# Startup reordering: load order of constants and weights, packed weight layout, and granularity of the masking handoff

A Trainium2 kernel in raw Bass, reviewed for correctness before it was run.

## The reference

~~~python
import numpy as np
import jax
import jax.numpy as jnp
def _softmax(x, axis=-1):
    return jax.nn.softmax(x, axis=axis)
def _gelu(x):
    return jax.nn.gelu(x, approximate=True)
def _silu(x):
    return jax.nn.silu(x)
def _sigmoid(x):
    return jax.nn.sigmoid(x)
def _layernorm(x, axis=-1, eps=1e-05):
    m = jnp.mean(x, axis=axis, keepdims=True)
    v = jnp.var(x, axis=axis, keepdims=True)
    return (x - m) / jnp.sqrt(v + eps)
def _scatter_add(tgt, idx, src, axis=0):
    return tgt.at[idx].add(src)
def _segment_sum(src, seg, n):
    return jax.ops.segment_sum(src, seg, n)
kernel_name = 'mk_audio_tower_d1_tok_aud1d512_r4_948a04'
def setup_inputs(seed: int=0):
    np.random.seed(seed)
    _w = jnp.asarray
    def _rec_inputs():
        import jax
        import jax.numpy as jnp
        _rk = jax.random.key(seed)
        x = -0.00238186 + 1.00146 * jax.random.normal(jax.random.fold_in(_rk, 1), (64, 5000), jnp.float32)
        return x
    x = _rec_inputs()
    def _L0_tok_setup():
        import jax, jax.numpy as jnp
        import numpy as np
        B, E, G, P = (8, 16, 5000, 128)
        MASK_DENSITY = 0.1
        key = jax.random.key(seed)
        k_x, k_w, k_m = jax.random.split(key, 3)
        x = jax.random.normal(k_x, (B, G), dtype=jnp.float32)
        weight = jax.random.normal(k_w, (E, G, P), dtype=jnp.float32) * 0.01
        bias = jnp.zeros((E, P), dtype=jnp.float32)
        mask = (jax.random.uniform(k_m, (G, P)) < MASK_DENSITY).astype(jnp.float32)
        return {'x': x, 'weight': weight, 'bias': bias, 'mask': mask}
    _L0_tok_all = _L0_tok_setup()
    _L0_tok_in = {k: v for k, v in _L0_tok_all.items() if k in ('weight', 'bias', 'mask')}
    del _L0_tok_all
    def _L0_attn_setup():
        import jax, jax.numpy as jnp
        import numpy as np
        B, S, IN, HID, H, D, FF = (8, 512, 128, 128, 8, 64, 512)
        EPS = 1e-05
        def layer_norm(x, g, b):
            m = jnp.mean(x, axis=-1, keepdims=True)
            v = jnp.mean(jnp.square(x - m), axis=-1, keepdims=True)
            return (x - m) * jax.lax.rsqrt(v + EPS) * g + b
        def delta_rule(q, k, v, beta):
            def step(W, inp):
                qt, kt, vt, bt = inp
                wk = jnp.einsum('bhde,bhe->bhd', W, kt)
                v_new = bt * (vt - wk)
                W = W + jnp.einsum('bhd,bhe->bhde', v_new, kt)
                out = jnp.einsum('bhde,bhe->bhd', W, qt)
                return (W, out)
            bsz = q.shape[1]
            W0 = jnp.zeros((bsz, H, D, D), dtype=q.dtype)
            _, outs = jax.lax.scan(step, W0, (q, k, v, beta))
            return outs
        def fast_ff(x, ln_g, ln_b, slow_w, out_w):
            slen, bsz, _ = x.shape
            h = layer_norm(x, ln_g, ln_b)
            qkvb = jnp.einsum('sbi,oi->sbo', h, slow_w).reshape(slen, bsz, H, 3 * D + 1)
            q, k, v, beta = jnp.split(qkvb, [D, 2 * D, 3 * D], axis=-1)
            q = jax.nn.softmax(q, axis=-1)
            k = jax.nn.softmax(k, axis=-1)
            beta = jax.nn.sigmoid(beta)
            attn = delta_rule(q, k, v, beta)
            o = jnp.einsum('sbd,od->sbo', attn.reshape(slen, bsz, H * D), out_w)
            return x + o
        def ffn(x, ln_g, ln_b, w1, b1, w2, b2):
            h = layer_norm(x, ln_g, ln_b)
            h = jax.nn.relu(jnp.einsum('sbi,fi->sbf', h, w1) + b1)
            return x + jnp.einsum('sbf,of->sbo', h, w2) + b2
        key = jax.random.key(seed)
        ks = jax.random.split(key, 8)
        s = 0.02
        return {'x': jax.random.normal(ks[0], (B, S, IN), jnp.float32), 'ip_w': s * jax.random.normal(ks[1], (HID, IN), jnp.float32), 'ip_b': jnp.zeros((HID,), jnp.float32), 'fw_ln_g': jnp.ones((2, HID), jnp.float32), 'fw_ln_b': jnp.zeros((2, HID), jnp.float32), 'fw_slow_w': s * jax.random.normal(ks[2], (2, H * (3 * D + 1), HID), jnp.float32), 'fw_out_w': s * jax.random.normal(ks[3], (2, HID, H * D), jnp.float32), 'ff_ln_g': jnp.ones((HID,), jnp.float32), 'ff_ln_b': jnp.zeros((HID,), jnp.float32), 'ff_w1': s * jax.random.normal(ks[4], (FF, HID), jnp.float32), 'ff_b1': jnp.zeros((FF,), jnp.float32), 'ff_w2': s * jax.random.normal(ks[5], (HID, FF), jnp.float32), 'ff_b2': jnp.zeros((HID,), jnp.float32)}
    _L0_attn_all = _L0_attn_setup()
    _L0_attn_in = {k: v for k, v in _L0_attn_all.items() if k in ('ip_w', 'ip_b', 'fw_ln_g', 'fw_ln_b', 'fw_slow_w', 'fw_out_w', 'ff_ln_g', 'ff_ln_b', 'ff_w1', 'ff_b1', 'ff_w2', 'ff_b2')}
    del _L0_attn_all
    def _L0_ffn_setup():
        import jax, jax.numpy as jnp
        import numpy as np
        import math
        D_MODEL = 128
        N_EXPERTS = 128
        TOP_K = 8
        N_HEADS = 8
        D_KEYS = 128
        HALF = D_KEYS // 2
        N_BATCH, T_SEQ = (2, 512)
        key = jax.random.key(seed)
        k1, k2, k3, k4, k5, k6 = jax.random.split(key, 6)
        queries = jax.random.normal(k1, (N_BATCH, T_SEQ, D_MODEL), dtype=jnp.float32)
        bound_q = 1.0 / math.sqrt(D_MODEL)
        Wq = jax.random.uniform(k2, (N_HEADS * D_KEYS, D_MODEL), minval=-bound_q, maxval=bound_q, dtype=jnp.float32)
        bq = jax.random.uniform(k3, (N_HEADS * D_KEYS,), minval=-bound_q, maxval=bound_q, dtype=jnp.float32)
        bound_k = 1.0 / math.sqrt(HALF)
        keys = jax.random.uniform(k4, (N_HEADS, 2, N_EXPERTS, HALF), minval=-bound_k, maxval=bound_k, dtype=jnp.float32)
        std = D_MODEL ** (-0.5)
        w_down_embed = std * jax.random.normal(k5, (N_EXPERTS * N_EXPERTS, D_MODEL), dtype=jnp.float32)
        w_up_embed = std * jax.random.normal(k6, (N_EXPERTS * N_EXPERTS, D_MODEL), dtype=jnp.float32)
        return {'queries': queries, 'Wq': Wq, 'bq': bq, 'keys': keys, 'w_down_embed': w_down_embed, 'w_up_embed': w_up_embed}
    _L0_ffn_all = _L0_ffn_setup()
    _L0_ffn_in = {k: v for k, v in _L0_ffn_all.items() if k in ('Wq', 'bq', 'keys', 'w_down_embed', 'w_up_embed')}
    del _L0_ffn_all
    return {'x': x, 'L0_tok_weight': _L0_tok_in['weight'], 'L0_tok_bias': _L0_tok_in['bias'], 'L0_tok_mask': _L0_tok_in['mask'], 'L0_attn_ip_w': _L0_attn_in['ip_w'], 'L0_attn_ip_b': _L0_attn_in['ip_b'], 'L0_attn_fw_ln_g': _L0_attn_in['fw_ln_g'], 'L0_attn_fw_ln_b': _L0_attn_in['fw_ln_b'], 'L0_attn_fw_slow_w': _L0_attn_in['fw_slow_w'], 'L0_attn_fw_out_w': _L0_attn_in['fw_out_w'], 'L0_attn_ff_ln_g': _L0_attn_in['ff_ln_g'], 'L0_attn_ff_ln_b': _L0_attn_in['ff_ln_b'], 'L0_attn_ff_w1': _L0_attn_in['ff_w1'], 'L0_attn_ff_b1': _L0_attn_in['ff_b1'], 'L0_attn_ff_w2': _L0_attn_in['ff_w2'], 'L0_attn_ff_b2': _L0_attn_in['ff_b2'], 'L0_ffn_Wq': _L0_ffn_in['Wq'], 'L0_ffn_bq': _L0_ffn_in['bq'], 'L0_ffn_keys': _L0_ffn_in['keys'], 'L0_ffn_w_down_embed': _L0_ffn_in['w_down_embed'], 'L0_ffn_w_up_embed': _L0_ffn_in['w_up_embed']}
def reference(x, L0_tok_weight, L0_tok_bias, L0_tok_mask, L0_attn_ip_w, L0_attn_ip_b, L0_attn_fw_ln_g, L0_attn_fw_ln_b, L0_attn_fw_slow_w, L0_attn_fw_out_w, L0_attn_ff_ln_g, L0_attn_ff_ln_b, L0_attn_ff_w1, L0_attn_ff_b1, L0_attn_ff_w2, L0_attn_ff_b2, L0_ffn_Wq, L0_ffn_bq, L0_ffn_keys, L0_ffn_w_down_embed, L0_ffn_w_up_embed):
    import jax
    import jax.numpy as jnp
    def _L0_tok_ref(x, weight, bias, mask):
        import jax, jax.numpy as jnp
        import numpy as np
        B, E, G, P = (8, 16, 5000, 128)
        MASK_DENSITY = 0.1
        W = weight * mask[None, :, :]
        out = jnp.einsum('bg,egp->bep', x, W)
        return out + bias[None, :, :]
    def _L0_attn_ref(x, ip_w, ip_b, fw_ln_g, fw_ln_b, fw_slow_w, fw_out_w, ff_ln_g, ff_ln_b, ff_w1, ff_b1, ff_w2, ff_b2):
        import jax, jax.numpy as jnp
        import numpy as np
        B, S, IN, HID, H, D, FF = (8, 512, 128, 128, 8, 64, 512)
        EPS = 1e-05
        def layer_norm(x, g, b):
            m = jnp.mean(x, axis=-1, keepdims=True)
            v = jnp.mean(jnp.square(x - m), axis=-1, keepdims=True)
            return (x - m) * jax.lax.rsqrt(v + EPS) * g + b
        def delta_rule(q, k, v, beta):
            def step(W, inp):
                qt, kt, vt, bt = inp
                wk = jnp.einsum('bhde,bhe->bhd', W, kt)
                v_new = bt * (vt - wk)
                W = W + jnp.einsum('bhd,bhe->bhde', v_new, kt)
                out = jnp.einsum('bhde,bhe->bhd', W, qt)
                return (W, out)
            bsz = q.shape[1]
            W0 = jnp.zeros((bsz, H, D, D), dtype=q.dtype)
            _, outs = jax.lax.scan(step, W0, (q, k, v, beta))
            return outs
        def fast_ff(x, ln_g, ln_b, slow_w, out_w):
            slen, bsz, _ = x.shape
            h = layer_norm(x, ln_g, ln_b)
            qkvb = jnp.einsum('sbi,oi->sbo', h, slow_w).reshape(slen, bsz, H, 3 * D + 1)
            q, k, v, beta = jnp.split(qkvb, [D, 2 * D, 3 * D], axis=-1)
            q = jax.nn.softmax(q, axis=-1)
            k = jax.nn.softmax(k, axis=-1)
            beta = jax.nn.sigmoid(beta)
            attn = delta_rule(q, k, v, beta)
            o = jnp.einsum('sbd,od->sbo', attn.reshape(slen, bsz, H * D), out_w)
            return x + o
        def ffn(x, ln_g, ln_b, w1, b1, w2, b2):
            h = layer_norm(x, ln_g, ln_b)
            h = jax.nn.relu(jnp.einsum('sbi,fi->sbf', h, w1) + b1)
            return x + jnp.einsum('sbf,of->sbo', h, w2) + b2
        out = jnp.einsum('bsi,hi->bsh', x, ip_w) + ip_b
        out = out.transpose(1, 0, 2)
        out = fast_ff(out, fw_ln_g[0], fw_ln_b[0], fw_slow_w[0], fw_out_w[0])
        out = ffn(out, ff_ln_g, ff_ln_b, ff_w1, ff_b1, ff_w2, ff_b2)
        out = fast_ff(out, fw_ln_g[1], fw_ln_b[1], fw_slow_w[1], fw_out_w[1])
        return out.transpose(1, 0, 2)
    def _L0_ffn_ref(queries, Wq, bq, keys, w_down_embed, w_up_embed):
        import jax, jax.numpy as jnp
        import numpy as np
        import math
        D_MODEL = 128
        N_EXPERTS = 128
        TOP_K = 8
        N_HEADS = 8
        D_KEYS = 128
        HALF = D_KEYS // 2
        N_BATCH, T_SEQ = (2, 512)
        N, T, D = queries.shape
        H, E, K = (N_HEADS, N_EXPERTS, TOP_K)
        q_tok = queries.reshape(-1, D)
        qh = q_tok @ Wq.T + bq
        qh = qh.reshape(-1, H, 2, HALF)
        sub_scores = jnp.einsum('nhcf,hcef->nhce', qh, keys)
        s, idx = jax.lax.top_k(sub_scores, K)
        all_scores = (s[:, :, 0, :, None] + s[:, :, 1, None, :]).reshape(-1, H, K * K)
        all_idx = (idx[:, :, 0, :, None] * E + idx[:, :, 1, None, :]).reshape(-1, H, K * K)
        best_s, best_pos = jax.lax.top_k(all_scores, K)
        indices = jnp.take_along_axis(all_idx, best_pos, axis=-1)
        w_down = w_down_embed[indices]
        w_up = w_up_embed[indices]
        x = jnp.einsum('nd,nhkd->nhk', q_tok, w_down)
        x = jax.nn.gelu(x)
        vals = x * jax.nn.softmax(best_s, axis=-1)
        out = jnp.einsum('nhk,nhkd->nd', vals, w_up)
        return out.reshape(N, T, D)
    h = _L0_tok_ref(x, L0_tok_weight, L0_tok_bias, L0_tok_mask)
    h = h + _L0_attn_ref(_layernorm(h, axis=-1), L0_attn_ip_w, L0_attn_ip_b, L0_attn_fw_ln_g, L0_attn_fw_ln_b, L0_attn_fw_slow_w, L0_attn_fw_out_w, L0_attn_ff_ln_g, L0_attn_ff_ln_b, L0_attn_ff_w1, L0_attn_ff_b1, L0_attn_ff_w2, L0_attn_ff_b2)
    h = h + _L0_ffn_ref(_layernorm(h, axis=-1), L0_ffn_Wq, L0_ffn_bq, L0_ffn_keys, L0_ffn_w_down_embed, L0_ffn_w_up_embed)
    return h
_drawn_inputs = setup_inputs
def setup_inputs(seed=0):
    import zlib
    import numpy as np
    out = dict(_drawn_inputs(seed))
    spreads = {'L0_tok_bias': (0.0, 0.1),
     'L0_attn_ip_b': (0.0, 0.1),
     'L0_attn_fw_ln_g': (1.0, 0.6),
     'L0_attn_fw_ln_b': (0.0, 0.577),
     'L0_attn_ff_ln_g': (1.0, 0.2),
     'L0_attn_ff_ln_b': (0.0, 0.1),
     'L0_attn_ff_b1': (0.0, 0.1),
     'L0_attn_ff_b2': (0.0, 0.1)}
    factors = {}
    for name, (base, spread) in spreads.items():
        noise = np.random.default_rng([zlib.crc32(name.encode()), seed]).standard_normal(out[name].shape)
        drawn = base * np.exp(spread * noise) if base else spread * noise
        out[name] = jnp.asarray(drawn.astype(out[name].dtype))
    for name, factor in factors.items():
        out[name] = (out[name] * factor).astype(out[name].dtype)
    return out
~~~

## The kernel before

This version passed the check below.

Parts that the change does not touch are left out, as marked.

~~~python
from contextlib import ExitStack
import numpy as np
import concourse.bass as bass
from concourse import mybir
F32 = mybir.dt.float32
U32 = mybir.dt.uint32
I32 = mybir.dt.int32
ALU = mybir.AluOpType
ACT = mybir.ActivationFunctionType
AX = mybir.AxisListType
B, G = 64, 5000
S, P = 16, 128
H, D = 8, 64
HP = H // 2
FC = 4
K = 8
SLOTS = H * K
TILES = B * S // P
GP = 125
GC = G // GP
CG = 4
WG = GC // CG
RING = 4
EPS = 1e-5
QKV = 3 * H * D + H
OFF = {}
_at = 0
for _name, _n in (("ip", P), ("slow0", QKV), ("slow1", QKV), ("out0", HP * P), ("out1", HP * P),
                  ("w1", FC * P), ("w2", FC * P), ("wq", H * P), ("keys", H * P),
                  ("g0", 1), ("b0", 1), ("g1", 1), ("b1", 1), ("gf", 1), ("bf", 1), ("fb1", FC), ("bq", H)):
    OFF[_name] = _at
    _at += _n
PACKED = _at
(P_U, P_S, P_T2, P_A2, P_T4, P_T4T, P_A4, P_T8T, P_Y, P_W, P_Z) = range(1, 12)
PRODUCTS = 11
(V_T2T, V_U8, V_S, V_A2, V_A4, V_R) = range(1, 7)
MOVED_V = 6
(C_U, C_T2, C_T4, C_T4T, C_T8T, C_Y, C_Z) = range(1, 8)
MOVED_C = 7
NORMS = 5
CHUNKS = 4
CS = SLOTS // CHUNKS
PARTS = 8
SP = SLOTS // PARTS
def build(nc, weight, x_t, mask, packed, bias, rows, fconst, iconst, table, h_dram, out):
    with ExitStack() as ctx:
        def sb(name, shape, dt=F32):
            return ctx.enter_context(nc.sbuf_tensor(name, shape, dt))
        def sem(name):
            return ctx.enter_context(nc.semaphore(name))
        mats = sb("mats", [P, PACKED])
        bias_sb = sb("bias_sb", [P, P])
        rows_sb = sb("rows_sb", [P, 2 * P])
# ... lines 54 to 56 left out
        x_mem = sb("x_mem", [P, GC * B])
        mask_sb, x_sb = mask_mem[0:GP, :], x_mem[0:GP, :]
        ring = sb("ring", [P, RING, S // 2 * CG * P])
        rows_got = ring[:, :, :].rearrange("p r (s n) -> p (r s) n", n=2 * P)
        h_cols = sb("h_cols", [P, 2, 512])
        h_tok = sb("h_tok", [P, TILES, P])
# ... lines 63 to 67 left out
        def mat(name, n, w=P):
            return mats[:, OFF[name] + n * w:OFF[name] + (n + 1) * w]
        stats = sb("stats", [P, 6])
        mv = sb("mv", [P, 2])
# ... lines 72 to 82 left out
        h_s = sb("h_s", [P, P])
        ff = x_mem[:, (H + HP) * P:(H + HP + FC) * P].rearrange("p (n q) -> p n q", n=FC)
        nmax = sb("nmax", [P, 2 * H])
        esum = sb("esum", [P, 2 * H])
# ... lines 87 to 93 left out
        rhs_v = [sb(f"rhs_v{n}", [P, H, D]) for n in range(2)]
        ek_t = h_cols[:, 0, :].rearrange("p (i q) -> p i q", i=HP)
        ekc_t = sb("ekc_t", [P, HP, 2, P])
        eq_t = sb("eq_t", [P, HP, 2, P])
        def halves(name, width=P):
            return [sb(f"{name}{g}", [P, H // 2, width]) for g in range(2)]
# ... lines 100 to 103 left out
        z = y
        o_t = x_mem[:, H * P:H * P + HP * P].rearrange("p (i q) -> p i q", i=HP)
        qh_t = x_mem[:, 0:H * P].rearrange("p (h q) -> p h q", h=H)
        best = sb("best", [P, 2, H, K])
# ... lines 108 to 125 left out
        xd = sb("xd", [P, CS])
        g1, g2 = sb("g1_", [P, CS]), sb("g2_", [P, CS])
        g3, g4 = sb("g3_", [P, CS]), sb("g4_", [P, CS])
        th = sb("th", [P, CS])
        val = sb("val", [P, SLOTS])
        diag = mask_mem[:, CS * P:2 * CS * P].rearrange("p (b s q) -> p b s q", b=2, s=SP)
        cand = mask_mem[:, 2 * CS * P:2 * CS * P + H * K * K].rearrange("p (h a b) -> p h a b", h=H, a=K)
        hot = mask_mem[:, 2 * CS * P + H * K * K:2 * CS * P + 2 * H * K * K].rearrange("p (s a) -> p s a", a=K)
        ps = ctx.enter_context(nc.psum_tensor("ps", [P, 8 * 512], F32))
        def bank(n, lo=0, hi=512):
            return ps[:, 512 * n + lo:512 * n + hi]
        QB, KB, VB = 1, 0, 2
        SOLVE = ((3, 4), (5, 6))
        UP = 7
        NORM_BANK = (1, 2, 0, 5, 3)
        SCORE_BANK = (2, 0, 1, 2)
        w_landed = [sem(f"w_landed{n}") for n in range(RING)]
        x_landed, mask_landed, mats_landed = sem("x_landed"), sem("mask_landed"), sem("mats_landed")
        consts_landed = sem("consts_landed")
        masked, w_used, h_summed, h_copied = sem("masked"), sem("w_used"), sem("h_summed"), sem("h_copied")
        h_stored, h_loaded = sem("h_stored"), sem("h_loaded")
        f_done, m_done, s_done, c_done = sem("f_done"), sem("m_done"), sem("s_done"), sem("c_done")
        setup_done = sem("setup_done")
        norm_ready = [sem(f"norm_ready{n}") for n in range(NORMS)]
        norm_turned = [sem(f"norm_turned{n}") for n in range(NORMS)]
        norm_moved = [sem(f"norm_moved{n}") for n in range(NORMS)]
        proj_ready = sem("proj_ready")
        (qk_ready, v_ready, beta_ready, tb_ready, nmax_ready, e_ready, eq_ready, ekc_ready, rhs_ready, ek_turned,
         eq_turned, ekc_turned, ek_moved, eq_moved, ekc_moved, o_ready, o_moved, att_ready) = (
            [sem(f"{name}{n}") for n in range(2)] for name in (
                "qk_ready", "v_ready", "beta_ready", "tb_ready", "nmax_ready", "e_ready", "eq_ready", "ekc_ready",
                "rhs_ready", "ek_turned", "eq_turned", "ekc_turned", "ek_moved", "eq_moved", "ekc_moved", "o_ready",
                "o_moved", "att_ready"))
        product, moved_v, moved_c = ([[sem(f"{name}{n}{g}") for g in range(2)] for n in range(2)]
                                     for name in ("product", "moved_v", "moved_c"))
        scores_used = sem("scores_used")
        att_used, biased = sem("att_used"), sem("biased")
        ff1_ready, ff1_moved, ff2_ready = sem("ff1_ready"), sem("ff1_moved"), sem("ff2_ready")
        qh_ready, qh_moved, scores_ready = sem("qh_ready"), sem("qh_moved"), sem("scores_ready")
        top_shifted, top_exped, idx_ready = sem("top_shifted"), sem("top_exped"), sem("idx_ready")
        got = [sem(f"got{n}") for n in range(CHUNKS)]
        u_ready, th_ready, val_ready, diag_ready, up_done = (sem("u_ready"), sem("th_ready"), sem("val_ready"),
                                                             sem("diag_ready"), sem("up_done"))
        out_ready, out_stored = sem("out_ready"), sem("out_stored")
        def at(t, a_tile, n):
            return t * a_tile + n
        block = ctx.enter_context(nc.Block())
        @block.sync
        def _(sp):
            sp.dma_start(x_sb[:, :], x_t).then_inc(x_landed, 16)
            w_view = weight.rearrange("e (p c) q -> p e (c q)", p=GP)
            for n in range(2 * WG):
                grp, half = n // 2, n % 2
                if n >= RING:
                    sp.wait_ge(w_used, n - RING + 1)
                sp.dma_start(ring[0:GP, n % RING, :].rearrange("p (e k) -> p e k", e=S // 2),
                             w_view[:, S // 2 * half:S // 2 * (half + 1), CG * P * grp:CG * P * (grp + 1)]
                             ).then_inc(w_landed[n % RING], 16)
            h_view = h_dram.rearrange("b (f j i) q -> j b f (i q)", f=2, j=2)
            sp.wait_ge(h_copied, 2)
            for j in range(2):
                sp.dma_start(h_view[j], h_cols[B * j:B * (j + 1), :, :]).then_inc(h_stored, 16)
            sp.wait_ge(h_stored, 32)
            sp.dma_start(h_tok[:, :, :], h_dram.rearrange("(t a) e q -> (a e) t q", t=TILES)).then_inc(h_loaded, 16)
            out_view = out.rearrange("(t a) e q -> t (a e) q", t=TILES)
            with sp.Fori(0, TILES) as t:
                sp.wait_ge(out_ready, t + 1)
                sp.dma_start(out_view[bass.ds(t, 1), :, :].rearrange("t p q -> p (t q)"),
                             h_tok[:, bass.ds(t, 1), :].rearrange("p t q -> p (t q)")).then_inc(out_stored, 16)
            sp.wait_ge(out_stored, 16 * TILES)
        @block.gpsimd
        def _(pool):
            def gather(t, first):
                pool.wait_ge(idx_ready, t + 1)
                for c in range(CHUNKS):
                    if not first:
                        pool.wait_ge(up_done, at(t, PARTS, 2 * (c + 1) - PARTS))
                    pool.nop(nofuse=True)
                    for s in range(CS * c, CS * (c + 1)):
                        pool.indirect_dma_start(
                            out=rows_got[:, s, :], out_offset=None, in_=table,
                            in_offset=bass.IndirectOffsetOnAxis(ap=idx_now[:, s:s + 1], axis=0)
                        ).then_inc(got[c], 16)
            gather(0, True)
            with pool.Fori(1, TILES) as t:
                gather(t, False)
        @block.scalar
        def _(act):
            act.dma_start(mask_sb, mask.rearrange("(p c) q -> p (c q)", p=GP)).then_inc(mask_landed, 16)
            act.dma_start(fc_sb[:, :], fconst).then_inc(consts_landed, 16)
            act.dma_start(ic_sb[:, :], iconst).then_inc(consts_landed, 16)
            for n in range(P // S):
                act.dma_start(bias_sb[S * n:S * (n + 1), :], bias).then_inc(consts_landed, 16)
            act.dma_start(rows_sb[:, :], rows.partition_broadcast(P)).then_inc(consts_landed, 16)
            act.dma_start(mats[:, :], packed).then_inc(mats_landed, 16)
            act.wait_ge(consts_landed, 16 * (3 + P // S))
            act.wait_ge(mats_landed, 16)
            for f in range(2):
                act.wait_ge(h_summed, f + 1)
                nc.scalar.activation(h_cols[:, f, :], bank(f), ACT.Copy).then_inc(h_copied, 1)
            AFFINE = (None, ("g0", "b0"), ("gf", "bf"), ("g1", "b1"), None)
            def move_norm(t, n):
                act.wait_ge(norm_turned[n], t + 1)
                src = bank(NORM_BANK[n], 0, P)
                if AFFINE[n] is None:
                    nc.scalar.activation(normed_t[n], src, ACT.Copy).then_inc(norm_moved[n], 1)
                else:
                    g, b = AFFINE[n]
                    nc.scalar.activation(normed_t[n], src, ACT.Identity,
                                         bias=mat(b, 0, 1), scale=mat(g, 0, 1)).then_inc(norm_moved[n], 1)
            def beta(t, l):
                act.wait_ge(beta_ready[l], at(t, 1, 1))
                nc.scalar.activation(tb[:, :], bank(QB, 0, H), ACT.Tanh, scale=0.5).then_inc(tb_ready[l], 1)
            def exps(t, l, n):
                act.wait_ge(nmax_ready[l], at(t, 2, n + 1))
                for h in range(H):
                    j = (1 - n) * H + h
                    nc.scalar.activation(eqk[:, j, :], bank((KB, QB)[n], D * h, D * (h + 1)), ACT.Exp,
                                         bias=nmax[:, j:j + 1], accum_out=esum[:, j:j + 1]).then_inc(e_ready[l], 1)
            def move_keys(t, l):
                act.wait_ge(ek_turned[l], at(t, 1, 1))
                nc.scalar.activation(ek_t, bank(KB), ACT.Copy).then_inc(ek_moved[l], 1)
            def move_rest(t, l):
                def spread(dst, n, s):
                    for f in range(2):
                        rows = slice(D * f, D * (f + 1))
                        nc.scalar.activation(dst[rows, :, f, :], bank(n)[rows, :].rearrange("p (i q) -> p i q", i=HP),
                                             ACT.Copy).then_inc(s, 1)
                act.wait_ge(ekc_turned[l], at(t, 1, 1))
                spread(ekc_t, VB, ekc_moved[l])
                act.wait_ge(eq_turned[l], at(t, 1, 1))
                spread(eq_t, QB, eq_moved[l])
            def move(t, l, p, dst, n, width=P):
                for f in range(2):
                    act.wait_ge(product[l][f], at(t, PRODUCTS, p))
                    nc.scalar.activation(dst[f][:, :, :], bank(SOLVE[f][n], 0, H // 2 * width),
                                         ACT.Copy).then_inc(moved_c[l][f], 1)
            def move_out(t, l):
                act.wait_ge(o_ready[l], at(t, 1, 1))
                nc.scalar.activation(o_t[:, :, :], bank(3), ACT.Copy).then_inc(o_moved[l], 1)
            def relu(t):
                act.wait_ge(ff1_ready, t + 1)
                for n in range(FC):
                    nc.scalar.activation(ff[:, n, :], bank(VB, P * n, P * (n + 1)), ACT.Relu,
                                         bias=mat("fb1", n, 1)).then_inc(ff1_moved, 1)
            def product_queries(t):
                act.wait_ge(qh_ready, t + 1)
                for h in range(H):
                    nc.scalar.activation(qh_t[:, h, :], ps[:, P * h:P * (h + 1)], ACT.Identity,
                                         bias=mat("bq", h, 1)).then_inc(qh_moved, 1)
            def top_exp(t):
                act.wait_ge(top_shifted, t + 1)
                nc.scalar.activation(w_exp[:, :, :], shifted[:, :, :], ACT.Exp).then_inc(top_exped, 1)
            def gelu(t, c):
                act.wait_ge(u_ready, at(t, CHUNKS, c + 1))
                nc.scalar.activation(th[:, :], g3[:, :], ACT.Tanh, scale=0.7978845608028654).then_inc(th_ready, 1)
            def diagonals(t, m):
                act.wait_ge(val_ready, at(t, CHUNKS, m * SP // CS + 1))
                if m >= 2:
                    act.wait_ge(up_done, at(t, PARTS, m - 1))
                for k in range(SP):
                    s = SP * m + k
# ... lines 288 to 377 left out
            step(3, 2, 1, 0, None)
            with act.Fori(2, TILES - 2) as t:
                step(t + 2, t + 1, t, t - 1, t - 2)
            step(None, TILES - 1, TILES - 2, TILES - 3, TILES - 4)
# ... lines 382 to 389 left out
        def _(dve):
            v = nc.vector
            class Line:
                def __init__(self, done, a_tile=None):
                    self.done, self.a_tile, self.t, self.n = done, a_tile, 0, 0
                def start(self, t):
                    if isinstance(self.t, int) and self.a_tile is None and self.n:
                        self.a_tile = self.n
                    assert self.n in (0, self.a_tile)
                    self.t, self.n = t, 0
                def did(self, instruction):
                    self.n += 1
                    return instruction.then_inc(self.done, 1)
                def settle(self, alone=False):
                    dve.wait_ge(self.done, at(self.t, self.a_tile, self.n) if self.a_tile else self.n)
                    if alone:
                        dve.nop(nofuse=True)
            first, middle, second = Line(f_done), Line(m_done), Line(s_done)
            experts = Line(c_done, 1 + 2 * PARTS + 3 * CHUNKS)
            def hold():
                dve.nop(nofuse=True)
            dve.wait_ge(consts_landed, 16 * (3 + P // S))
            for dst in (ekc_t, eq_t):
                v.memset(dst[:, :, :, :], 0.0).then_inc(setup_done, 1)
            for dst in (*t2t, *a2, *a4):
                v.tensor_copy(dst[:, :, :], ident.unsqueeze(1).broadcast_to([P, HP, P])).then_inc(setup_done, 1)
            dve.wait_ge(mask_landed, 16)
            for n in range(2 * WG):
                grp = n // 2
                w = ring[0:GP, n % RING, :].rearrange("p (e k) -> p e k", e=S // 2)
                m = mask_sb[:, CG * P * grp:CG * P * (grp + 1)]
                dve.wait_ge(w_landed[n % RING], 16 * (n // RING + 1))
                v.tensor_tensor(w, w, m.unsqueeze(1).broadcast_to([GP, S // 2, CG * P]), ALU.mult).then_inc(masked, 1)
            dve.wait_ge(setup_done, 8)
            dve.wait_ge(h_loaded, 16)
            v.tensor_tensor(h_tok[:, :, :], h_tok[:, :, :], bias_sb[:, :].unsqueeze(1).broadcast_to([P, TILES, P]),
                            ALU.add).then_inc(biased, 1)
            dve.wait_ge(biased, 1)
            dve.wait_ge(mats_landed, 16)
            def layer_norm(line, n, src):
                line.did(v.bn_stats(stats[:, :], src))
                line.settle(alone=True)
                line.did(v.bn_aggr(mv[:, :], stats[:, :]))
                line.settle()
                line.did(v.tensor_scalar(var[:, :], mv[:, 1:2], EPS, None, ALU.add))
                line.settle()
                line.did(v.tensor_scalar(rs[:, :].bitcast(I32), var[:, :].bitcast(I32), -0.5, float(0x5F3759DF),
                                         ALU.mult, ALU.add))
                line.did(v.tensor_scalar(var2[:, :], var[:, :], -0.5, None, ALU.mult))
                line.settle()
                for _ in range(3):
                    line.did(v.scalar_tensor_tensor(rs2[:, :], rs[:, :], var2[:, :], rs[:, :], ALU.mult, ALU.mult))
                    line.settle()
                    line.did(v.scalar_tensor_tensor(rs[:, :], rs2[:, :], 1.5, rs[:, :], ALU.add, ALU.mult))
                    line.settle()
                v.tensor_scalar(normed[n], src, mv[:, 0:1], rs[:, :], ALU.subtract,
                                ALU.mult).then_inc(norm_ready[n], 1)
            def maxima(t, l, n):
                j = (1 - n) * H
# ... lines 449 to 451 left out
            def scale_keys(line, t, l):
                def wide(x):
                    return x.unsqueeze(2).broadcast_to([P, H, D])
                dve.wait_ge(tb_ready[l], at(t, 1, 1))
                line.did(v.tensor_scalar(beta[:, :], tb[:, :], 0.5, 0.5, ALU.mult, ALU.add))
                dve.wait_ge(e_ready[l], at(t, 2 * H, H))
                line.did(v.reciprocal(rsum[:, H:2 * H], esum[:, H:2 * H]))
                line.settle()
                line.did(v.tensor_tensor(rb[:, :], beta[:, :], rsum[:, H:2 * H], ALU.mult))
                line.settle()
                line.did(v.scalar_tensor_tensor(rrb[:, :], rb[:, :], -1.0, rsum[:, H:2 * H], ALU.mult, ALU.mult))
                line.settle()
                v.tensor_tensor(ekc[:, :, :], eqk[:, H:2 * H, :], wide(rrb[:, :]), ALU.mult).then_inc(ekc_ready[l], 1)
                dve.wait_ge(v_ready[l], at(t, 1, 1))
                v.tensor_tensor(rhs_v[l][:, :, :], bank(VB).rearrange("p (h d) -> p h d", d=D), wide(rb[:, :]),
                                ALU.mult).then_inc(rhs_ready[l], 1)
            def scale_queries(line, t, l):
                dve.wait_ge(e_ready[l], at(t, 2 * H, 2 * H))
                line.did(v.reciprocal(rsum[:, 0:H], esum[:, 0:H]))
                line.settle()
                v.tensor_tensor(eqk[:, 0:H, :], eqk[:, 0:H, :], rsum[:, 0:H].unsqueeze(2).broadcast_to([P, H, D]),
                                ALU.mult).then_inc(eq_ready[l], 1)
            def masks(m):
                return m.unsqueeze(1).broadcast_to([P, H // 2, P])
            def four(f, n):
                return bank(SOLVE[f][n]).rearrange("p (i q) -> p i q", i=H // 2)
            def move_scores(t, l):
                for f in range(2):
                    dve.wait_ge(moved_c[l][f], at(t, MOVED_C, C_U))
                    hold()
                    v.copy_predicated(t2t[f][:, :, :], masks(m1t), four(f, 0)).then_inc(moved_v[l][f], 1)
                    v.tensor_tensor(u8[f][:, :, :], four(f, 0), masks(mask_u8), ALU.mult).then_inc(moved_v[l][f], 1)
                for f in range(2):
                    dve.wait_ge(product[l][f], at(t, PRODUCTS, P_S))
                    v.tensor_tensor(s_m[f][:, :, :], four(f, 1), masks(mask_s), ALU.mult).then_inc(moved_v[l][f], 1)
            def move_masked(t, l, p, dst, n, m):
                for f in range(2):
# ... lines 489 to 510 left out
            def pair_tops(t):
                second.did(v.tensor_tensor(cand, best[:, 0, :, :].unsqueeze(3).broadcast_to([P, H, K, K]),
                                           best[:, 1, :, :].unsqueeze(2).broadcast_to([P, H, K, K]), ALU.add))
                dve.wait_ge(scores_used, at(t, 4, 4))
                second.did(v.tensor_copy(bestf[:, :, :, :], besti[:, :, :, :]))
# ... lines 516 to 518 left out
                second.settle()
                v.tensor_tensor(shifted[:, :, :], top[:, :, :], top[:, :, 0:1].broadcast_to([P, H, K]),
                                ALU.subtract).then_inc(top_shifted, 1)
                for h in range(H):
# ... lines 523 to 530 left out
            def pair_numbers(t):
                for c in range(2):
                    second.did(v.tensor_tensor(hot, posf[:, c, :].unsqueeze(2).broadcast_to([P, SLOTS, K]),
                                               iota8.unsqueeze(1).broadcast_to([P, SLOTS, K]), ALU.is_equal))
                    second.settle()
                    hot4 = hot.rearrange("p (h k) a -> p h k a", h=H)
                    second.did(v.tensor_tensor(hot4, hot4, bestf[:, c, :, :].unsqueeze(2).broadcast_to([P, H, K, K]),
                                               ALU.mult))
                    second.settle()
                    second.did(v.tensor_reduce(half_i[:, c, :], hot, AX.X, ALU.add))
                    second.settle()
                second.did(v.scalar_tensor_tensor(idx_next[:, :], half_i[:, 0, :], float(P), half_i[:, 1, :],
                                                  ALU.mult, ALU.add))
                second.settle()
            def weights(t):
# ... lines 546 to 550 left out
                second.did(v.scalar_tensor_tensor(w_next[:, :].rearrange("p (h k) -> p h k", h=H), w_exp[:, :, :], 0.5,
                                                  w_rec[:, :].unsqueeze(2).broadcast_to([P, H, K]),
                                                  ALU.mult, ALU.mult))
                second.settle()
            def dot(t, m):
# ... lines 556 to 558 left out
                experts.did(v.tensor_tensor(prod[:, :, :], rows_got[:, s:s + SP, 0:P],
                                            q_now[:, :].unsqueeze(1).broadcast_to([P, SP, P]), ALU.mult))
                experts.settle()
                experts.did(v.tensor_reduce(xd[:, s - CS * c:s - CS * c + SP], prod[:, :, :], AX.X, ALU.add))
                experts.settle()
            def cube(t, c):
# ... lines 565 to 567 left out
                experts.settle()
                v.tensor_tensor(g3[:, :], g2[:, :], xd[:, :], ALU.mult).then_inc(u_ready, 1)
            def gate(t, c):
                dve.wait_ge(th_ready, at(t, CHUNKS, c + 1))
                experts.did(v.scalar_tensor_tensor(g4[:, :], th[:, :], 1.0, xd[:, :], ALU.add, ALU.mult))
                experts.settle()
                v.tensor_tensor(val[:, CS * c:CS * (c + 1)], g4[:, :], w_now[:, CS * c:CS * (c + 1)],
                                ALU.mult).then_inc(val_ready, 1)
            def tile_of(t):
                if isinstance(t, int):
# ... lines 578 to 713 left out
            with dve.Fori(2, TILES - 2) as t:
                step(t + 2, t + 1, t, t - 1, t - 2)
            step(None, TILES - 1, TILES - 2, TILES - 3, TILES - 4)
            step(None, None, TILES - 1, TILES - 2, TILES - 3)
            experts.start(TILES - 1)
            finish(TILES - 2)
            hand_over_residual(experts, TILES - 2)
            for c in range(CHUNKS):
                dot(TILES - 1, 2 * c)
                dot(TILES - 1, 2 * c + 1)
                cube(TILES - 1, c)
                gate(TILES - 1, c)
            finish(TILES - 1)
        @block.tensor
        def _(pe):
            pe.wait_ge(x_landed, 16)
            for n in range(2 * WG):
                grp, half = n // 2, n % 2
                pe.wait_ge(masked, n + 1)
                w = ring[0:GP, n % RING, :].rearrange("p (e c q) -> p e c q", e=S // 2, c=CG)
                for k in range(CG):
                    c = CG * grp + k
                    for j in range(2):
                        last = nc.tensor.matmul(
                            bank(half)[B * j:B * (j + 1), :].rearrange("p (e q) -> p e q", e=S // 4),
                            x_sb[:, B * c:B * (c + 1)], w[:, S // 4 * j:S // 4 * (j + 1), k, :],
                            start=(c == 0), stop=(c == GC - 1))
                last.then_inc(w_used, 1)
                if grp == WG - 1:
                    pe.nop(nofuse=True)
                    nc.tensor.drain().then_inc(h_summed, 1)
            pe.wait_ge(mats_landed, 16)
            pe.wait_ge(consts_landed, 16 * (3 + P // S))
            mm = nc.tensor.matmul
            def turn_norm(t, n):
                pe.wait_ge(norm_ready[n], t + 1)
                nc.tensor.transpose(bank(NORM_BANK[n], 0, P), normed[n], ident).then_inc(norm_turned[n], 1)
            def project(t):
                pe.wait_ge(norm_moved[0], t + 1)
                mm(bank(1, 0, P), normed_t[0], mat("ip", 0), start=True, stop=True).then_inc(proj_ready, 1)
            def keys_values(t, l):
                n, w = (1, 3)[l], f"slow{l}"
                pe.wait_ge(norm_moved[n], t + 1)
                mm(bank(KB), normed_t[n], mat(w, 1, H * D), start=True, stop=True).then_inc(qk_ready[l], 1)
                mm(bank(QB, 0, H), normed_t[n], mats[:, OFF[w] + 3 * H * D:OFF[w] + QKV],
                   start=True, stop=True).then_inc(beta_ready[l], 1)
                mm(bank(VB), normed_t[n], mat(w, 2, H * D), start=True, stop=True).then_inc(v_ready[l], 1)
            def queries(t, l):
                n, w = (1, 3)[l], f"slow{l}"
                pe.wait_ge(tb_ready[l], at(t, 1, 1))
                mm(bank(QB), normed_t[n], mat(w, 0, H * D), start=True, stop=True).then_inc(qk_ready[l], 1)
            def turn_four(n, src, s):
                for i in range(HP):
                    last = nc.tensor.transpose(bank(n, P * i, P * (i + 1)), src[:, i, :], ident)
                last.then_inc(s, 1)
            pairs = eqk[:, :, :].rearrange("p (i f) d -> p i (f d)", f=2)
            def turn_keys(t, l):
                pe.wait_ge(e_ready[l], at(t, 2 * H, H))
                turn_four(KB, pairs[:, HP:2 * HP], ek_turned[l])
            def turn_rest(t, l):
                pe.wait_ge(ekc_ready[l], at(t, 1, 1))
                pe.wait_ge(rhs_ready[l], at(t, 1, 1))
                turn_four(VB, ekc[:, :, :].rearrange("p (i f) d -> p i (f d)", f=2), ekc_turned[l])
                pe.wait_ge(eq_ready[l], at(t, 1, 1))
                turn_four(QB, pairs[:, 0:HP], eq_turned[l])
            def scores(l, n, rhs, g):
                for i in range(2):
# ... lines 781 to 828 left out
            def solve_off(t, l):
                for f in range(2):
                    pe.wait_ge(moved_c[l][f], at(t, MOVED_C, C_Y))
                    multiply(l, f, 0, u8[f], y[f], D)
            def solve_last(t, l):
                for f in range(2):
                    pe.wait_ge(moved_v[l][f], at(t, MOVED_V, V_R))
                    multiply(l, f, 1, t8t[f], right_side(l, f), D)
            def outputs(t, l):
                for f in range(2):
                    pe.wait_ge(moved_c[l][f], at(t, MOVED_C, C_Z))
                    pe.nop(nofuse=True)
                    for j in range(H // 2):
                        i, row = (H // 2 * f + j) // 2, D * (j % 2)
                        last = mm(bank(3)[row:row + D, P * i:P * (i + 1)], z[f][:, j, :], s_m[f][:, j, :],
                                  start=True, stop=True)
                last.then_inc(o_ready[l], 1)
            def project_out(t, l):
                pe.wait_ge(o_moved[l], at(t, 1, 1))
                for i in range(HP):
                    last = mm(bank(5, 0, P), o_t[:, i, :], mat(f"out{l}", i), start=(i == 0), stop=(i == HP - 1))
                last.then_inc(att_ready[l], 1)
            def feed_in(t):
                pe.wait_ge(norm_moved[2], t + 1)
                for n in range(FC):
                    last = mm(bank(VB, P * n, P * (n + 1)), mat("w1", n), normed_t[2], start=True, stop=True)
                last.then_inc(ff1_ready, 1)
            def feed_out(t):
                for n in range(FC):
                    pe.wait_ge(ff1_moved, at(t, FC, n + 1))
                    last = mm(bank(0, 0, P), ff[:, n, :], mat("w2", n), start=(n == 0), stop=(n == FC - 1))
                last.then_inc(ff2_ready, 1)
            def product_queries(t):
                pe.wait_ge(norm_moved[4], t + 1)
                for h in range(H):
                    last = mm(ps[:, P * h:P * (h + 1)], mat("wq", h), normed_t[4], start=True, stop=True)
                last.then_inc(qh_ready, 1)
            def key_products(t, q):
# ... lines 867 to 870 left out
                for i in range(4):
                    h = lo + i
                    last = mm(bank(SCORE_BANK[q], P * i, P * (i + 1)), qh_t[D * c:D * (c + 1), h, :],
                              mat("keys", h)[D * c:D * (c + 1), :], start=True, stop=True)
                last.then_inc(scores_ready, 1)
            def up(t, m):
# ... lines 877 to 1000 left out
def constants():
    i = np.arange(P)
    row, col = i[:, None], i[None, :]
    same = row // S == col // S
    def off_diagonal(n):
        return (row // (2 * n) == col // (2 * n)) & (row // n % 2 == 1) & (col // n % 2 == 0)
    f = np.concatenate([np.eye(P), off_diagonal(8).T, same & (row <= col), np.tile(np.arange(K), (P, 1))], axis=1)
    m = np.concatenate([off_diagonal(1).T, off_diagonal(2), off_diagonal(4)], axis=1)
    return f.astype(np.float32), m.astype(np.int32)
def kernel(x, L0_tok_weight, L0_tok_bias, L0_tok_mask, L0_attn_ip_w, L0_attn_ip_b, L0_attn_fw_ln_g, L0_attn_fw_ln_b,
           L0_attn_fw_slow_w, L0_attn_fw_out_w, L0_attn_ff_ln_g, L0_attn_ff_ln_b, L0_attn_ff_w1, L0_attn_ff_b1,
           L0_attn_ff_w2, L0_attn_ff_b2, L0_ffn_Wq, L0_ffn_bq, L0_ffn_keys, L0_ffn_w_down_embed, L0_ffn_w_up_embed):
    import concourse.bacc as bacc
    from concourse.bass_utils import run_bass_kernel_spmd
    def slow(w):
        w = np.asarray(w).reshape(H, 3 * D + 1, P)
        parts = [w[:, D * n:D * (n + 1)].reshape(H * D, P) for n in range(3)] + [w[:, 3 * D]]
        return np.concatenate(parts, axis=0).T
    def chunked(w):
        w = np.asarray(w)
        return w.reshape(w.shape[0], -1, P).transpose(2, 1, 0).reshape(P, -1)
    def column(v):
        return np.asarray(v).reshape(-1, P).T
    packed = np.concatenate([
        np.asarray(L0_attn_ip_w).T, slow(L0_attn_fw_slow_w[0]), slow(L0_attn_fw_slow_w[1]),
        chunked(L0_attn_fw_out_w[0]), chunked(L0_attn_fw_out_w[1]),
        np.asarray(L0_attn_ff_w1).T, chunked(L0_attn_ff_w2), np.asarray(L0_ffn_Wq).T,
        np.asarray(L0_ffn_keys).transpose(1, 3, 0, 2).reshape(P, H * P),
        column(L0_attn_fw_ln_g[0]), column(L0_attn_fw_ln_b[0]), column(L0_attn_fw_ln_g[1]), column(L0_attn_fw_ln_b[1]),
        column(L0_attn_ff_ln_g), column(L0_attn_ff_ln_b), column(L0_attn_ff_b1), column(L0_ffn_bq)], axis=1)
    assert packed.shape == (P, PACKED)
    fconst, iconst = constants()
    arrays = {
        "weight": np.asarray(L0_tok_weight),
        "x_t": np.asarray(x).T.reshape(GP, GC * B),
        "mask": np.asarray(L0_tok_mask),
        "packed": packed,
        "bias": np.asarray(L0_tok_bias),
        "rows": np.concatenate([np.asarray(L0_attn_ip_b), np.asarray(L0_attn_ff_b2)]),
        "fconst": fconst,
        "iconst": iconst,
        "table": np.concatenate([np.asarray(L0_ffn_w_down_embed), np.asarray(L0_ffn_w_up_embed)], axis=1),
    }
    nc = bacc.Bacc("TRN2", target_bir_lowering=False, num_devices=1)
    arrays = {k: np.ascontiguousarray(a) for k, a in arrays.items()}
    args = [nc.dram_tensor(k, a.shape, mybir.dt.from_np(a.dtype), kind="ExternalInput").ap() for k, a in arrays.items()]
    h_dram = nc.dram_tensor("h_dram", (B, S, P), F32, kind="Internal").ap()
    out = nc.dram_tensor("out", (B, S, P), F32, kind="ExternalOutput").ap()
# ... lines 1049 to 1052 left out
~~~

## The change

The kernel opens by streaming a large masked weight through a four-slot ring. This version gives that stream the DMA engines first, with the mask right behind `x_t` on the sync queue and constants and matrices held back until the ring has advanced. The packed matrix is reordered so that what layer 0 needs before its output projection lands first, and the rest lands under its own semaphore before the first output projection. Masking is split into two halves per ring slot so that the tensor engine can start on the first half while the vector engine masks the second.

~~~diff
--- before.py
+++ after.py
@@ -24,14 +24,16 @@
 EPS = 1e-5
 QKV = 3 * H * D + H
 OFF = {}
 _at = 0
-for _name, _n in (("ip", P), ("slow0", QKV), ("slow1", QKV), ("out0", HP * P), ("out1", HP * P),
-                  ("w1", FC * P), ("w2", FC * P), ("wq", H * P), ("keys", H * P),
-                  ("g0", 1), ("b0", 1), ("g1", 1), ("b1", 1), ("gf", 1), ("bf", 1), ("fb1", FC), ("bq", H)):
+for _name, _n in (("ip", P), ("slow0", QKV),
+                  ("g0", 1), ("b0", 1), ("g1", 1), ("b1", 1), ("gf", 1), ("bf", 1), ("fb1", FC), ("bq", H),
+                  ("out0", HP * P), ("w1", FC * P), ("w2", FC * P), ("slow1", QKV), ("out1", HP * P),
+                  ("wq", H * P), ("keys", H * P)):
     OFF[_name] = _at
     _at += _n
 PACKED = _at
+EARLY = OFF["out0"]
 (P_U, P_S, P_T2, P_A2, P_T4, P_T4T, P_A4, P_T8T, P_Y, P_W, P_Z) = range(1, 12)
 PRODUCTS = 11
 (V_T2T, V_U8, V_S, V_A2, V_A4, V_R) = range(1, 7)
 MOVED_V = 6
@@ -140,9 +142,9 @@
         NORM_BANK = (1, 2, 0, 5, 3)
         SCORE_BANK = (2, 0, 1, 2)
         w_landed = [sem(f"w_landed{n}") for n in range(RING)]
         x_landed, mask_landed, mats_landed = sem("x_landed"), sem("mask_landed"), sem("mats_landed")
-        consts_landed = sem("consts_landed")
+        consts_landed, late_landed = sem("consts_landed"), sem("late_landed")
         masked, w_used, h_summed, h_copied = sem("masked"), sem("w_used"), sem("h_summed"), sem("h_copied")
         h_stored, h_loaded = sem("h_stored"), sem("h_loaded")
         f_done, m_done, s_done, c_done = sem("f_done"), sem("m_done"), sem("s_done"), sem("c_done")
         setup_done = sem("setup_done")
@@ -173,8 +175,9 @@
         @block.sync
         def _(sp):
             sp.dma_start(x_sb[:, :], x_t).then_inc(x_landed, 16)
             w_view = weight.rearrange("e (p c) q -> p e (c q)", p=GP)
+            sp.dma_start(mask_sb, mask.rearrange("(p c) q -> p (c q)", p=GP)).then_inc(mask_landed, 16)
             for n in range(2 * WG):
                 grp, half = n // 2, n % 2
                 if n >= RING:
                     sp.wait_ge(w_used, n - RING + 1)
@@ -210,15 +213,18 @@
             with pool.Fori(1, TILES) as t:
                 gather(t, False)
         @block.scalar
         def _(act):
-            act.dma_start(mask_sb, mask.rearrange("(p c) q -> p (c q)", p=GP)).then_inc(mask_landed, 16)
+            act.wait_ge(w_used, RING)
             act.dma_start(fc_sb[:, :], fconst).then_inc(consts_landed, 16)
             act.dma_start(ic_sb[:, :], iconst).then_inc(consts_landed, 16)
             for n in range(P // S):
                 act.dma_start(bias_sb[S * n:S * (n + 1), :], bias).then_inc(consts_landed, 16)
             act.dma_start(rows_sb[:, :], rows.partition_broadcast(P)).then_inc(consts_landed, 16)
-            act.dma_start(mats[:, :], packed).then_inc(mats_landed, 16)
+            act.wait_ge(w_used, 2 * WG - RING)
+            act.dma_start(mats[:, 0:EARLY], packed[:, 0:EARLY]).then_inc(mats_landed, 16)
+            act.wait_ge(w_used, 2 * WG - 1)
+            act.dma_start(mats[:, EARLY:PACKED], packed[:, EARLY:PACKED]).then_inc(late_landed, 16)
             act.wait_ge(consts_landed, 16 * (3 + P // S))
             act.wait_ge(mats_landed, 16)
             for f in range(2):
                 act.wait_ge(h_summed, f + 1)
@@ -407,20 +413,22 @@
             first, middle, second = Line(f_done), Line(m_done), Line(s_done)
             experts = Line(c_done, 1 + 2 * PARTS + 3 * CHUNKS)
             def hold():
                 dve.nop(nofuse=True)
+            dve.wait_ge(mask_landed, 16)
+            for n in range(2 * WG):
+                grp = n // 2
+                dve.wait_ge(w_landed[n % RING], 16 * (n // RING + 1))
+                for k in range(0, CG, CG // 2):
+                    w = ring[0:GP, n % RING, :].rearrange("p (e k) -> p e k", e=S // 2)[:, :, P * k:P * (k + CG // 2)]
+                    m = mask_sb[:, P * (CG * grp + k):P * (CG * grp + k + CG // 2)]
+                    v.tensor_tensor(w, w, m.unsqueeze(1).broadcast_to([GP, S // 2, CG // 2 * P]),
+                                    ALU.mult).then_inc(masked, 1)
             dve.wait_ge(consts_landed, 16 * (3 + P // S))
             for dst in (ekc_t, eq_t):
                 v.memset(dst[:, :, :, :], 0.0).then_inc(setup_done, 1)
             for dst in (*t2t, *a2, *a4):
                 v.tensor_copy(dst[:, :, :], ident.unsqueeze(1).broadcast_to([P, HP, P])).then_inc(setup_done, 1)
-            dve.wait_ge(mask_landed, 16)
-            for n in range(2 * WG):
-                grp = n // 2
-                w = ring[0:GP, n % RING, :].rearrange("p (e k) -> p e k", e=S // 2)
-                m = mask_sb[:, CG * P * grp:CG * P * (grp + 1)]
-                dve.wait_ge(w_landed[n % RING], 16 * (n // RING + 1))
-                v.tensor_tensor(w, w, m.unsqueeze(1).broadcast_to([GP, S // 2, CG * P]), ALU.mult).then_inc(masked, 1)
             dve.wait_ge(setup_done, 8)
             dve.wait_ge(h_loaded, 16)
             v.tensor_tensor(h_tok[:, :, :], h_tok[:, :, :], bias_sb[:, :].unsqueeze(1).broadcast_to([P, TILES, P]),
                             ALU.add).then_inc(biased, 1)
@@ -728,12 +736,13 @@
         def _(pe):
             pe.wait_ge(x_landed, 16)
             for n in range(2 * WG):
                 grp, half = n // 2, n % 2
-                pe.wait_ge(masked, n + 1)
                 w = ring[0:GP, n % RING, :].rearrange("p (e c q) -> p e c q", e=S // 2, c=CG)
                 for k in range(CG):
                     c = CG * grp + k
+                    if k % (CG // 2) == 0:
+                        pe.wait_ge(masked, 2 * n + k // (CG // 2) + 1)
                     for j in range(2):
                         last = nc.tensor.matmul(
                             bank(half)[B * j:B * (j + 1), :].rearrange("p (e q) -> p e q", e=S // 4),
                             x_sb[:, B * c:B * (c + 1)], w[:, S // 4 * j:S // 4 * (j + 1), k, :],
@@ -843,8 +852,10 @@
                         last = mm(bank(3)[row:row + D, P * i:P * (i + 1)], z[f][:, j, :], s_m[f][:, j, :],
                                   start=True, stop=True)
                 last.then_inc(o_ready[l], 1)
             def project_out(t, l):
+                if isinstance(t, int) and t + l == 0:
+                    pe.wait_ge(late_landed, 16)
                 pe.wait_ge(o_moved[l], at(t, 1, 1))
                 for i in range(HP):
                     last = mm(bank(5, 0, P), o_t[:, i, :], mat(f"out{l}", i), start=(i == 0), stop=(i == HP - 1))
                 last.then_inc(att_ready[l], 1)
@@ -1021,14 +1032,14 @@
         return w.reshape(w.shape[0], -1, P).transpose(2, 1, 0).reshape(P, -1)
     def column(v):
         return np.asarray(v).reshape(-1, P).T
     packed = np.concatenate([
-        np.asarray(L0_attn_ip_w).T, slow(L0_attn_fw_slow_w[0]), slow(L0_attn_fw_slow_w[1]),
-        chunked(L0_attn_fw_out_w[0]), chunked(L0_attn_fw_out_w[1]),
-        np.asarray(L0_attn_ff_w1).T, chunked(L0_attn_ff_w2), np.asarray(L0_ffn_Wq).T,
-        np.asarray(L0_ffn_keys).transpose(1, 3, 0, 2).reshape(P, H * P),
+        np.asarray(L0_attn_ip_w).T, slow(L0_attn_fw_slow_w[0]),
         column(L0_attn_fw_ln_g[0]), column(L0_attn_fw_ln_b[0]), column(L0_attn_fw_ln_g[1]), column(L0_attn_fw_ln_b[1]),
-        column(L0_attn_ff_ln_g), column(L0_attn_ff_ln_b), column(L0_attn_ff_b1), column(L0_ffn_bq)], axis=1)
+        column(L0_attn_ff_ln_g), column(L0_attn_ff_ln_b), column(L0_attn_ff_b1), column(L0_ffn_bq),
+        chunked(L0_attn_fw_out_w[0]), np.asarray(L0_attn_ff_w1).T, chunked(L0_attn_ff_w2),
+        slow(L0_attn_fw_slow_w[1]), chunked(L0_attn_fw_out_w[1]), np.asarray(L0_ffn_Wq).T,
+        np.asarray(L0_ffn_keys).transpose(1, 3, 0, 2).reshape(P, H * P)], axis=1)
     assert packed.shape == (P, PACKED)
     fconst, iconst = constants()
     arrays = {
         "weight": np.asarray(L0_tok_weight),
~~~

## The check

The check is the build for the chip, then a run in the instruction-level simulator with its race detector on. The run must end, and the outputs must be finite and agree with the reference within bounds. The ways it can end:

A. it passes
B. a data race: two accesses to the same memory (SBUF, PSUM or DRAM) that nothing orders, a PSUM bank conflict among them
C. a semaphore race: a wait that different increments can meet, or an increment or clear that is not ordered with a wait and can change what the wait sees
D. deadlock or hang: instructions wait on each other for ever, whether the build finds the cycle, the simulator stops, or the run times out
E. NaN or inf turns up in an output or on the way
F. wrong values: finite, but they differ from the reference by more than the check allows
G. a read of memory that was never written or still holds another tile's data, or an access out of bounds
H. the build refuses the kernel: no space, an operand or instruction that the hardware rules do not allow, or a check of the builder such as low-precision accumulation
I. the chip stops the program with an error

## The review, before the run

The sizes are `GC = 40`, `CG = 4`, `WG = 10`, `RING = 4`, `TILES = 8`. The weight loop runs 20 trips.

**Masking handoff.** The vector engine now increments `masked` twice per trip, 40 in all. The tensor engine waits for `2 * n + k // (CG // 2) + 1`, which is 2n+1 at k=0 and 2n+2 at k=2. The last wait is 40, so counts and waits agree. The first half covers columns 0:256 of each `e` row, which are chunks 0 and 1. The second covers 256:512, chunks 2 and 3. Each matmul reads `w[:, ..., k, :]` only after the half holding k.

While the second half is written, the tensor engine reads the first. The bytes are disjoint but interleaved with a 512-element stride, so a detector that compared bounding ranges would report an overlap. The passing version already had two unordered stores through `h_view[j]` that interleave in DRAM the same way. That is good evidence of exact footprints.

**Ring reuse.** `last.then_inc(w_used, 1)` sits on the k=3 matmul, after the wait for 2n+2. Both mask halves and all reads of the slot therefore precede the refill behind `sp.wait_ge(w_used, n - RING + 1)`. The Trainium skill's TensorE page says matmuls finish in program order, which supports the single increment. The `w_landed` counts are unchanged.

**New waits on the scalar queue.** They are `w_used` at 4, 16 and 19, out of 20 increments, all from the tensor engine in order. Nothing in the weight loop needs constants or `mats`: it needs `x_landed`, `mask_landed`, `w_landed`, `masked` and, for the refills, `w_used`. The vector engine's `consts_landed` wait has moved behind the loop. Left in front, it would have closed a cycle, since constants now wait for `w_used >= 4`. `h_summed` is waited on after the late load is issued at 19, and trip 20 does not depend on the scalar engine.

**Constants.** Eleven DMAs (fc, ic, eight bias, rows) give 176, which matches `16 * (3 + P // S)`. The setup copies read `ident` after that wait. The eight setup increments still precede `dve.wait_ge(setup_done, 8)`.

**Mask.** One DMA on the sync queue has its own semaphore, and the vector engine waits for 16 before its first read. Later users of `mask_mem` remain behind the chain through `h_loaded`.

**Packed layout.** The new `OFF` order is ip, slow0, six affine columns, fb1, bq, out0, w1, w2, slow1, out1, wq, keys. The concatenation in `kernel` lists exactly that order. `EARLY` is 128+1544+18 = 1690 of 7330 columns. The shown readers go through `mat` or `OFF[w]`, so none depends on the old adjacency.

**Split matrix load.** The scalar engine reads only g/b, `fb1` and `bq`, all early and behind `mats_landed`. The first tensor products use ip and slow0, also early. Late columns are read only by the tensor engine.

The single guard is `if isinstance(t, int) and t + l == 0: pe.wait_ge(late_landed, 16)`. Tile 0 passes layer 0 in the unrolled prologue: the loop covers t = 2..5, where tile 0 appears only as `t - 2`, after `step(3, 2, 1, 0, None)`. The call therefore has integer arguments. `feed_in`, `feed_out`, slow1, out1, wq and keys for tile 0 depend on its result, and later tiles follow in tensor-engine program order. The early and late DMAs write disjoint columns.

**Shapes and numerics.** Each mask operand is `[GP, 8, 256]`, with `m` broadcast over the eight rows. The products and accumulation order are unchanged. `start=(c == 0)` still marks the first matmul of each bank half. No new PSUM access appears, and there is one more semaphore.

The place that deserves the least trust is the `late_landed` guard, because the step body that orders its callers is not shown. The interleaved mask halves come next.

Chances: A 91%, B 3%, C 1%, D 1%, E 0.5%, F 1%, G 1.5%, H 0.5%, I 0.5%.

Forecast: A.

## The result

The version passed the check.

## Which parts matter

Each of these was run through the same check:

- the change without its part at lines 214 to 220 (from `act.dma_start(mask_sb, mask.rearrange("(p c) q -> p (c q)", p=GP)).the`) of the kernel before: failed with a data race ("RaceCondition: Single-core race (core 0) / WRITE(mask_mem) without proper synchronization with prior op WRITE(mask_mem) that updates mask_landed to 16, but this WRITE only waited on mask_landed >= 0. Both are SDMA packets (numbered per (queue, engine) ring, over the whole run, in the order their producers registered them): prior is packets on HWDGE queue of Activation (qActDynamicHW) engines 0,1,2,3,4 (#0 on engine 0); current is packets on HWDGE queue of SP (qSPDynamicHW) engines 0,1,2,3,4 (#1 on engine 0): different DMA queues, and nothing but a waited")
- the change without its part at lines 411 to 422 (from `dve.wait_ge(consts_landed, 16 * (3 + P // S))`) of the kernel before: deadlocked ("DeadlockException: Deadlock detected! / simulate(): machine quiescent with 48 timeline(s) still parked — deadlock: /   core 0 I-120: parked on SemWait { wait: SyncWait { sync_type: semaphore, id: 195, ant_name: Some("idx_ready"), wait_mode: sem_ge_imm, wait_value: Some(1), wait_reg: None }, receive_overhead_ns: 8 }")

## Why

**Mask load.** The change adds the mask load to the sync queue, behind `x_t`, and deletes it from the scalar queue. Both halves of the move are needed. The run that kept the old scalar block issued the load twice into `mask_mem`, both counted on `mask_landed`. It failed as a data race: the prior write was on the Activation queue, the current one on the SP queue, and the latter "only waited on mask_landed >= 0". The complete change has one load of the mask and one wait for it, `dve.wait_ge(mask_landed, 16)`. That reverted block also lacks any increment of `late_landed`, so a hang in `project_out` would follow if the race were ignored (not run).

**Constants behind the weight stream.** The scalar engine now runs `act.wait_ge(w_used, RING)` before any constant load. This is safe because the vector engine's masking loop now stands in front of `dve.wait_ge(consts_landed, 16 * (3 + P // S))`.

The run with the old vector block deadlocked. In code order, on the three engines:
- Vector: the constants wait stands before the first `ALU.mult`, which would increment `masked`.
- Tensor: the wait for `masked` at 1, in trip n=0, stands before `last.then_inc(w_used, 1)`.
- Scalar: the wait for `w_used` at 4 stands before the first constant load.

So the vector engine waits for the scalar engine, the scalar engine for the tensor engine, and the tensor engine for the vector engine. The printed message names only a wait on `idx_ready`. By the code, that wait lies far downstream of this cycle.

**Two increments per slot.** There are 40 increments of `masked`, and the waits run from 1 to 40 through `2 * n + k // (CG // 2) + 1`. The reverted vector block also had this count wrong, with one increment per trip. Even with the constants wait moved, that would stop. After the tensor engine's trips 0 to 2, `w_used` is 3, so loads up to n=6 have been issued and `masked` reaches 7. Trip n=3 at k=2 needs 8, which needs load n=7, which needs `w_used` at 4 (counted, not run alone).

**Interleaved halves.** While the tensor engine reads columns 0:256 of each `e` row, the vector engine writes 256:512. The bytes are disjoint, and the detector accepted them. The slot is refilled only after the k=3 matmul's `w_used`, which follows both masked halves.

**Split matrices.** `EARLY` is 1690 of 7330 columns. The scalar engine reads `g0` and `b0` for layer 0's norm, ahead of the first output projection, with only `mats_landed` behind it, so those two columns must lie in the first part, and they do. `gf`/`bf`, `g1`/`b1`, `fb1` and `bq` lie there too; by the reference's order of layers, their reads come after that projection. Leaving `g0` and `b0` at the end would have let the scalar engine read columns nothing had ordered (not run). `OFF` and the concatenation list the same order. The assertion checks only the total shape, so two blocks swapped in one list would give wrong values without failing that assertion (not run).

**Late columns.** `pe.wait_ge(late_landed, 16)` is built for tile 0, layer 0, and the tensor engine's program order covers later uses. The passing run, with the race detector on, supports this. No run removes the guard.

**Not settled.** No run shows whether each of the three `w_used` thresholds is useful, whether the split of `mats` pays, or how much time the change saves.

## On a chip

The pass shows ordering and values in the simulator. It does not show that holding back the constants and matrices shortens the start on a chip, and nothing shown measures it. The Trainium skill's "DMA: Bandwidth & Descriptors" page says that loads from the sync and scalar queues share the same 16 DMA engines, so the gain depends on real contention there.

## The review in hindsight

The forecast was right. The deciding step was tracing the new scalar waits together with the moved vector wait: "Left in front, it would have closed a cycle, since constants now wait for `w_used >= 4`." The run with the old vector block deadlocked, as that sentence predicts. The count of 40 increments against a last wait of 40 closed the other risk in the same place.

One inference was weak. The review took the two `h_view[j]` stores as "good evidence of exact footprints". Both are issued by the sync engine, while the race message printed above treats "different DMA queues" as part of its finding. Stores from one queue may therefore be judged differently from a vector write beside a tensor read, and in DRAM rather than SBUF. The passing run, not that comparison, shows that the detector accepts the interleaved halves.

On the mask, the review noted the single load and its semaphore but did not work out what a leftover second load would do.

## What to carry to other kernels

When a load is moved to another queue, check that the old issue is gone: two loads into one buffer on one semaphore raced here. When a load is held back behind a progress semaphore, walk every engine from its first instruction to the increments that feed that semaphore, and look for a wait on the delayed load in front of them. When a handoff is split into finer steps, change the producer's increments and the consumer's wait values together, and count both to the last trip.
